# A change to a kernel

A Trainium2 kernel in Tile for eight cores. Each change is traced through the code before it is run; then its result is given, and at the end why.

## The kernel

This version passes the check below. Parts that the changes do not touch are left out, as marked.

~~~python
import numpy as np
import ml_dtypes
import concourse.bass as bass
import concourse.tile as tile
from concourse import mybir
from concourse.kernels.custom_comms.mesh import tile_mesh_allgather_device
BF = mybir.dt.bfloat16
FH = mybir.dt.float16
F32 = mybir.dt.float32
ALU = mybir.AluOpType
ACTF = mybir.ActivationFunctionType
AX = mybir.AxisListType
NEG = -1e38
OFFS = list(range(41)) + [128, 96, 384]
EPS = 1e-5
PW = 424
class Sched:
    def __init__(self, pools):
        self.pools = {k: [0.0] * n for k, n in pools.items()}
        self.eng = {}
        self.ev = {}
        self.tasks = []
        self.end = 0.0
        self.prio = 0
    def spawn(self, gen, prio=None):
        t = [gen, self.prio if prio is None else prio, self.end, None]
        self.step(t)
    def step(self, t):
        try:
            t[3] = next(t[0])
            if t not in self.tasks:
                self.tasks.append(t)
        except StopIteration:
            if t in self.tasks:
                self.tasks.remove(t)
    def done(self, *key):
        self.ev[key] = self.end
    def free(self, pool):
        self.pools[pool].append(self.end)
    def run(self):
# ... lines 41 to 71 left out
def input_shard_spec():
    return {"L0_attn_a_x": (("core_a", "core_b", "hbm"), None, None)}
def V(ap, *dims):
    return bass.AP(ap.tensor, ap.offset, [list(ap.ap[0])] + [list(d) for d in dims])
def const_table():
    t = np.zeros((128, 1024), np.float32)
    p = np.arange(128)
    t[:, 0:128] = np.eye(128)
    t[:, 128:136] = (p[:, None] // 16) == np.arange(8)[None, :]
    t[:, 136:180] = np.where(p[:, None] < np.array(OFFS)[None, :], NEG, 0.0)
    t[:, 180:308] = np.where(np.arange(128)[None, :] > p[:, None], NEG, 0.0)
    t[:, 308:436] = np.where(np.arange(128)[None, :] < p[:, None], NEG, 0.0)
    for r in range(4):
        t[r, 436 + 128 * r:436 + 128 * r + 128] = 1.0
    return t[:, :948].astype(ml_dtypes.bfloat16)
def kernel(tc, ins, outs):
# ... lines 88 to 91 left out
    btab = nc.inline_tensor(np.ascontiguousarray(tab[0:4, 436:]), name="btab")
    with (
# ... lines 94 to 97 left out
        tc.tile_pool(name="dram", bufs=1, space=bass.MemoryType.DRAM) as dp,
# ... lines 99 to 101 left out
def body(tc, nc, ins, out, ctab, btab, wp, rp, bigp, smp, dp):
    pe, dve, act, pool, sp = nc.tensor, nc.vector, nc.scalar, nc.gpsimd, nc.sync
    def W(shape, name, dt=BF, tag=None):
        return wp.tile(shape, dt, name=name, tag=tag or name)
    def R(shape, tag, dt=BF, bufs=2):
        return rp.tile(shape, dt, name=tag, tag=tag, bufs=bufs)
    def big():
        return bigp.tile([128, 1024], F32, name="bigt", tag="bigt")
    S = Sched({"big": 2, "sm": 4, "ffn": 2, "hx": 2, "xn": 3, "xt": 3, "oo": 2, "Pa": 1, "Pb": 2})
    done, free, spawn = S.done, S.free, S.spawn
    def small(dt=F32):
        return smp.tile([128, 512 if dt == F32 else 1024], dt, name="smallt", tag="smallt")
    def mm(o, l, r, start, stop):
        pe.matmul(o, l, r, start=start, stop=stop, skip_group_check=True)
    def row(name, n, dst, eng=sp):
        d = ins[name]
        d = d[tuple(slice(None) for _ in d.shape)]
        eng.dma_start(out=dst, in_=bass.AP(d.tensor, d.offset, [[0, 1], [1, n]]))
    xb = W([128, 4, 256], "xb")
    xin = ins["L0_attn_a_x"][0, :, :].rearrange("(i p) c -> p i c", p=128)
    sp.dma_start(out=xb[:, 0, :], in_=xin[:, 0, :])
    cst = W([128, 436], "cst")
    act.dma_start(out=cst[:], in_=ctab[:, :])
    wqkv = W([128, 2, 768], "wqkv")
    sp.dma_start(out=wqkv[:], in_=ins["L0_attn_a_w_qkv"][:, :].rearrange("(k p) c -> p k c", p=128))
    ident = cst[:, 0:128]
    se = W([44, 16], "se")
    act.dma_start(out=se[:], in_=ins["L0_attn_a_scale_embed"][:, :])
    sp.dma_start(out=xb[:, 1:4, :], in_=xin[:, 1:4, :])
    pb = W([128, 704], "pb")
    pbd = ins["L0_attn_a_pos_bias"][:, :]
    act.dma_start(out=pb[:], in_=bass.AP(pbd.tensor, pbd.offset, [[0, 128], [1, 704]]))
    IB = W([17, 704], "IB")
    sp.dma_start(out=IB[16:17, :], in_=bass.AP(pbd.tensor, pbd.offset, [[0, 1], [1, 704]]))
    gainb = W([128, 16], "gainb")
    gd = ins["L0_attn_a_if_gain"][:]
    sp.dma_start(out=gainb[:], in_=bass.AP(gd.tensor, gd.offset, [[0, 128], [1, 16]]))
    wout = W([128, 2, 256], "wout")
    sp.dma_start(out=wout[:], in_=ins["L0_attn_a_w_out"][:, :].rearrange("(k p) c -> p k c", p=128))
    AT = [W([128, 2688], "AT%d" % i, FH) for i in range(3)]
    AT = AT + [AT[0]]
    dsh = [dp.tile([128, 1168], FH, name="dsh%d" % i) for i in range(4)]
    x2 = [W([128, 256], "x2_%d" % i, F32) for i in range(4)]
    Wn = {}
    for n, k in (("q", 2), ("k", 3)):
        Wn[n] = (x2[k][:].bitcast(BF).rearrange("p (k c) -> p k c", k=2), W([1, 256], "bb" + n))
    for n in "vo":
        Wn[n] = (W([128, 2, 256], "Wb" + n), W([1, 256], "bb" + n))
    encW = W([128, 2, 512], "encW")
    s2cW = W([128, 4, 64], "s2cW")
    We1 = W([65, 8, 256], "We1")
    rW1 = W([65, 64], "rW1")
    rW2 = W([65, 8], "rW2")
    We2 = W([128, 16, 64], "We2")
    c2sW = W([64, 512], "c2sW")
    decW = W([128, 4, 256], "decW")
    encb = W([4, 128], "encb")
    c2sb = W([4, 128], "c2sb")
    be2r = W([1, 512], "be2r")
    decb = W([1, 256], "decb")
    colb = W([64, 1], "colb")
    blk = W([4, 512], "blk")
    lng = W([128, 256], "lng")
    lnb = W([128, 256], "lnb")
    def late_loads():
        yield "S", 0.6, None, 3.0
        sp.dma_start(out=encW[:], in_=ins["L0_ffn_enc_W"][:, :].rearrange("(k p) c -> p k c", p=128))
        yield "S", 0.6, None, 3.0
        sp.dma_start(out=encb[:], in_=ins["L0_ffn_enc_b"][:].rearrange("(k p) -> k p", p=128))
        yield "S", 0.6, None, 3.0
        sp.dma_start(out=blk[:], in_=btab[:, :])
        yield "S", 0.6, None, 3.0
        sp.dma_start(out=s2cW[:], in_=ins["L0_ffn_s2c_W"][:, :].rearrange("(k p) c -> p k c", p=128))
        d = ins["L0_ffn_s2c_b"][:]
        with nc.allow_non_contiguous_dma(reason="tiny"):
            yield "S", 0.6, None, 3.0
            sp.dma_start(out=colb[:], in_=bass.AP(d.tensor, d.offset, [[1, 64], [1, 1]]))
        yield "S", 0.6, None, 3.0
        sp.dma_start(out=We1[0:64, :, :], in_=ins["L0_ffn_We1"][:, :, :].rearrange("e m h -> m e h"))
        yield "S", 0.6, None, 3.0
        row("L0_ffn_be1", 2048, We1[64:65, :, :].rearrange("p e h -> p (e h)"))
        yield "S", 0.6, None, 3.0
        sp.dma_start(out=rW1[0:64, :], in_=ins["L0_ffn_rW1"][:, :])
        yield "S", 0.6, None, 3.0
        row("L0_ffn_rb1", 64, rW1[64:65, :])
        yield "S", 0.6, None, 3.0
        sp.dma_start(out=rW2[0:64, :], in_=ins["L0_ffn_rW2"][:, :])
        yield "S", 0.6, None, 3.0
        row("L0_ffn_rb2", 8, rW2[64:65, :])
        yield "S", 0.6, None, 3.0
        sp.dma_start(out=We2[:], in_=ins["L0_ffn_We2"][:, :, :].rearrange("e (k p) m -> p (e k) m", p=128))
        yield "S", 0.6, None, 3.0
        row("L0_ffn_be2", 512, be2r[:])
        yield "S", 0.6, None, 3.0
        sp.dma_start(out=c2sW[:], in_=ins["L0_ffn_c2s_W"][:, :])
        yield "S", 0.6, None, 3.0
        sp.dma_start(out=c2sb[:], in_=ins["L0_ffn_c2s_b"][:].rearrange("(k p) -> k p", p=128))
        yield "S", 0.6, None, 3.0
        sp.dma_start(out=decW[:], in_=ins["L0_ffn_dec_W"][:, :].rearrange("(k p) c -> p k c", p=128))
        yield "S", 0.6, None, 3.0
        row("L0_ffn_dec_b", 256, decb[:])
        done("loads1")
        for nm, t in (("L0_ffn_ln_g", lng), ("L0_ffn_ln_b", lnb)):
            d = ins[nm][:]
            yield "S", 0.6, None, 3.0
            sp.dma_start(out=t[:], in_=bass.AP(d.tensor, d.offset, [[0, 128], [1, 256]]))
        for n in "qkvo":
            t, b = Wn[n]
            yield "S", 0.6, None, 3.0
            sp.dma_start(out=t if n in "qk" else t[:], in_=ins["L0_attn_b_W" + n][:, :].rearrange("(k p) c -> p k c", p=128))
            yield "S", 0.6, None, 3.0
            row("L0_attn_b_b" + n, 256, b[:])
        done("loads")
    identh = W([128, 128], "identh", FH)
    mhalf = W([128, 1], "mhalf", F32)
    pool.memset(mhalf[:], -0.5)
    dve.tensor_copy(identh[:], ident)
    ones = W([128, 128], "ones")
    blockones = blk[:]
    cmask = cst[:, 180:308]
    cmaskT = cst[:, 308:436]
    xnT = W([128, 2, 608], "xnT", FH)
    qT = W([128, 2, 512], "qT", FH)
    kTe = W([128, 2, 608], "kTe", FH)
    kTo = W([128, 2, 610], "kTo", FH)
    dve.memset(xnT[:, :, 0:96], 0.0)
    dve.memset(kTe[:, :, 0:96], 0.0)
    dve.memset(kTo[:, :, 0:98], 0.0)
    prod = [W([128, 41, PW], "prod%d" % c, FH) for c in range(2)]
    vaug = [W([128, 16, 17], "vaug%d" % i, FH) for i in range(4)]
    v96 = [W([128, 16, 17], "v96_%d" % i, FH) for i in range(4)]
    mT = W([17, 640], "mT")
    cont = [W([65, 128], "cont%d" % i, FH) for i in range(3)]
    rhid = [W([65, 128], "rhid%d" % i, FH) for i in range(2)]
    nmps = [W([128, 4, 4, 32], "nmp%d" % i) for i in range(2)]
    twos = W([1, 1], "twos")
    def memsets_a():
        yield "V", 0.2
        dve.memset(mT[:], 1.0)
        dve.memset(mT[0:16, 512:640], NEG)
        yield "G", 0.6
        for i in range(4):
            pool.memset(vaug[i][:, :, 16:17], 1.0)
            pool.memset(v96[i][:, :, 16:17], 1.0)
        yield "G", 1.2
        pool.memset(AT[0][:].bitcast(F32), 0.0)
        for i in range(4):
            yield "S", 0.6
            sp.dma_start(out=dsh[i][:], in_=AT[0][:, 0:1168])
        for i in range(1, 3):
            yield "G", 1.2
            pool.memset(AT[i][:].bitcast(F32), 0.0)
        done("AT")
        yield "V", 0.2
        dve.memset(ones[:], 1.0)
        dve.memset(twos[:], 2.0)
        yield "G", 0.5
        for t in cont + rhid:
            pool.memset(t[64:65, :], 1.0)
        yield "G", 0.6
        for t in nmps:
            pool.memset(t[:].bitcast(F32), 0.0)
        done("memsets")
    serep = W([44, 8, 16], "serep")
# ... lines 266 to 268 left out
    def weights_a():
        yield "V", 0.2
        dve.tensor_copy(serep[:], V(se[:], [0, 8], [1, 16]))
        yield "P", 0.1, "sm"
        ps = small(BF)
        pe.transpose(ps[:, 0:44], serep[:].rearrange("p a b -> p (a b)"), ident[0:44, 0:44])
        yield "V", 0.6
        dve.tensor_scalar(seT[:], ps[:, 0:44], 0.25, 0.25, ALU.mult, ALU.add)
        free("sm")
        bm = cst[:, 128:136]
        dve.tensor_tensor(Wj[:], V(seT[:], [1, 44], [0, 8]), V(bm, [0, 44], [1, 8]), ALU.mult)
        yield "V", 1.2
        dve.tensor_tensor(BM0[:].rearrange("p (j h) -> p j h", h=16), pb[:].rearrange("p (j h) -> p j h", h=16),
                          V(cst[:, 136:180], [1, 44], [0, 16]), ALU.add)
        dve.tensor_copy(IB[0:16, :].rearrange("p (j h) -> p j h", h=16), V(ident[0:16, 0:16], [0, 44], [1, 16]))
        done("wa")
    cb = W([64, 1], "cb", F32)
    def prep_ffn():
        yield [("loads1",), ("memsets",)]
        yield "P", 0.2, "sm"
        ps = small()
        for k in range(4):
            mm(ps[0:64, 0:1], s2cW[:, k, :], ones[:, 0:1], k == 0, k == 3)
        yield "V", 0.13
        dve.tensor_scalar(cb[:], ps[0:64, 0:1], 0.5, colb[:, 0:1], ALU.mult, ALU.add)
        free("sm")
        done("cb")
        yield "P", 1.1, "sm"
        ps = small()
        for k in range(4):
            mm(ps[0:1, 0:256], ones[:, 0:1], decW[:, k, :], k == 0, False)
        mm(ps[0:1, 0:256], twos[0:1, 0:1], decb[:], False, True)
        yield "V", 0.7
        dve.tensor_copy(drow_hi[:], ps[0:1, 0:256])
        dve.tensor_tensor(drow_lo[:], ps[0:1, 0:256], drow_hi[:], ALU.subtract)
        free("sm")
        done("drow")
    drow_hi = W([1, 256], "drow_hi")
    drow_lo = W([1, 256], "drow_lo")
    Wp = {n: W([128, 2, 16, 32], "Wp" + n) for n in "qk"}
    brow = {n: W([1, 16, 32], "br" + n) for n in "qk"}
    def prep_b():
        yield [("loads",)]
        for n in "qk":
            t = Wp[n]
            yield "G", 0.5
            pool.memset(t[:].bitcast(F32), 0.0)
            src = Wn[n][0].rearrange("p k (h d) -> p k h d", d=16)
            for k in range(2):
                yield "G", 0.34
                pool.tensor_copy(t[:, k, :, 0:16], src[:, k, :, :])
            r = brow[n]
            yield "G", 0.6
            pool.memset(r[:], 0.0)
            pool.tensor_copy(r[:, :, 0:16], Wn[n][1][:].rearrange("p (h d) -> p h d", d=16))
            if n == "k":
                pool.memset(r[:, :, 16:17], 1.0)
        yield "G", 0.3
        for i in range(4):
            pool.memset(vb[i][:, :, 16:17], 1.0)
        done("pb")
    x1 = [W([128, 256], "x1_%d" % i, F32) for i in range(4)]
    x3 = x1
    fin = xb
    def ln_mv(src):
        st = R([128, 6], "lnst", F32, 3)
        dve.bn_stats(st[:], src)
        mv = R([128, 2], "lnmv", F32, 5)
        dve.bn_aggr(mv[:], st[:])
        return mv
    def ln_rs(mv, eps):
        ve = R([128, 1], "lnve", F32, 3)
        pool.tensor_scalar(ve[:], mv[:, 1:2], eps, 1.0, ALU.add, ALU.mult)
        rs = R([128, 1], "lnrs", F32, 5)
        pool.tensor_tensor(rs[:], ve[:], mhalf[:], ALU.pow)
        return rs
    def ln(src, box):
        yield "V", 0.45
        mv = ln_mv(src)
        yield "G", 0.66
        rs = ln_rs(mv, EPS)
        yield "V", 0.32, "xn"
        xn = R([128, 256], "xn", FH, 3)
        dve.tensor_scalar(xn[:], src, mv[:, 0:1], rs[:], ALU.subtract, ALU.mult)
        box.append(xn)
    def transpose2(xn, dst, tok, box=None):
        yield "P", 0.25, "sm xt" if tok == "xn" and dst is None else "sm"
        ps = small(FH)
        for k in range(2):
            pe.transpose(ps[:, 128 * k:128 * k + 128], xn[:, 128 * k:128 * k + 128], identh[:])
        if tok:
            free(tok)
        if dst is None:
            dst = R([128, 2, 128], "fxT", FH, 3)
            box.append(dst)
            dst = dst[:]
        yield "A", 0.27
        act.copy(dst, ps[:, 0:256].rearrange("p (k t) -> p k t", k=2))
        free("sm")
    def a_qkv(i):
        t0 = 128 * i
# ... lines 370 to 375 left out
        ps = small()
# ... lines 377 to 389 left out
        ps = small()
# ... lines 391 to 402 left out
        t0 = 128 * i
# ... lines 404 to 456 left out
    def a_tlayout(i):
        t0 = 128 * i
        p0 = 128 * (i % 3)
        J = 44 if i == 3 else 43
        yield [("prods", i, "V"), ("prods", i, "G"), ("farp", i), ("wa",)]
        yield "P", 3.2, "big"
        ps = big()
# ... lines 464 to 476 left out
        pt = small(BF)
        pe.transpose(pt[0:16, 0:128], nm[:], ident)
        yield "A", 0.16
        act.copy(mT[0:16, t0:t0 + 128], pt[0:16, 0:128])
        free("sm")
        done("mT", i)
    def a_slayout(i):
        s0 = 128 * i
        p0 = 128 * (i % 3)
        yield [("mT", i)] + ([("mT", i + 1)] if i < 3 else [])
        yield "P", 4.2, "big"
        ps = big()
        for b in range(2):
            js = range(0, 32) if b == 0 else range(32, 41)
            first = True
            for jj in js:
                for c in range(2):
                    mm(ps[:, jj * 16 + 8 * c:jj * 16 + 8 * c + 8], prod[c][:, jj, p0 + jj:p0 + jj + 128], Wj[:, jj, :], first, False)
                    first = False
        for jj in range(41):
            mm(ps[:, jj * 16:jj * 16 + 16], mT[:, s0 + jj:s0 + jj + 128], IB[:, jj * 16:jj * 16 + 16], False, True)
        done("sl", i)
        yield "A", 0.6, "Pa"
        P = R([128, 656], "Pa", FH, 1)
        act.activation(P[:], ps[:, 0:656], ACTF.Exp)
        free("big")
        if i == 3:
            yield [("aout", 1)]
        yield [("AT",)]
        yield "S", 2.5, None, 5.0
        d = dsh[i][:]
        sp.dma_start(out=bass.AP(d.tensor, d.offset, [[1168, 128], [1, 656]]), in_=P[:])
        free("Pa")
        for q in range(4):
            sp.dma_start(out=AT[i][32 * q:32 * q + 32, 512 * q:512 * q + 1152],
                         in_=bass.AP(d.tensor, d.offset + 32 * q * 1168, [[1152, 32], [1, 1152]]))
        done("AT", i)
    def a_out(i):
        yield [("AT", i), ("far", i), ("v", i)] + ([("AT", i - 1)] if i else [])
        yield "P", 1.8, "sm"
        o = small()
        for a, w in enumerate(farw[i]):
            mm(o[:, 0:272], ident, w[:].rearrange("p h d -> p (h d)"), a == 0, False)
        for h in range(16):
            mm(o[:, 17 * h:17 * h + 17], V(AT[i][:, h:h + 1], [16, 128]), vaug[i][:, h, :], False, i == 0)
        if i > 0:
            for h in range(16):
                mm(o[0:40, 17 * h:17 * h + 17], V(AT[i - 1][:, 2048 + h:2049 + h], [16, 40]), vaug[i - 1][:, h, :], False, True)
        done("aout", i)
        yield "V", 0.17
# ... lines 527 to 529 left out
        yield "G", 0.17
        pool.tensor_tensor(rl[:], rl[:], gainb[:], ALU.mult)
        yield "V", 0.34, "oo"
        on = R([128, 256], "on", FH, 2)
        dve.tensor_tensor(on[:].rearrange("p (h d) -> p h d", d=16), ov[:, :, 0:16], V(rl[:], [1, 16], [0, 16]), ALU.mult)
        free("sm")
        oT = R([128, 2, 128], "oT", FH, 2)
        yield from transpose2(on, oT[:], None)
        yield "P", 0.5, "sm"
        ps = small()
        for k in range(2):
            mm(ps[:, 0:256], oT[:, k, :], wout[:, k, :], k == 0, k == 1)
        free("oo")
        yield "V", 0.34
        dve.tensor_tensor(x1[i][:], ps[:, 0:256], xb[:, i, :], ALU.add)
        free("sm")
        done("x1", i)
    nf = [0]
    def f_router(ct, rh, key, box):
        yield "P", 0.15, "sm"
        ps = small()
        mm(ps[0:64, 0:128], rW1[:], ct[:], True, True)
        yield "A", 0.16
        act.activation(rh[0:64, :], ps[0:64, 0:128], ACTF.Tanh)
        free("sm")
        yield "P", 0.1, "sm"
        ps = small()
        mm(ps[:, 0:8], rh[:], rW2[:], True, True)
        yield "V", 0.2
        lg = R([128, 8], "lg", F32, 3)
        dve.tensor_copy(lg[:], ps[:, 0:8])
        free("sm")
        m8 = R([128, 8], "m8", F32, 3)
        dve.max(m8[:], lg[:])
        yield "G", 0.15
        nm = R([128, 1], "rnm", F32, 3)
        pool.tensor_scalar(nm[:], m8[:, 0:1], -1.0, 0.0, ALU.mult, ALU.add)
        yield "A", 0.2
        ex = R([128, 8], "rex", F32, 3)
        act.activation(ex[:], lg[:], ACTF.Exp, bias=nm[:])
        yield "V", 0.45
        gm = R([128, 8], "gm", F32, 3)
        gs = R([128, 1], "gs", F32, 3)
        dve.scalar_tensor_tensor(gm[:], lg[:], m8[:, 1:2], ex[:], ALU.is_ge, ALU.mult, accum_out=gs[:])
        gr = R([128, 1], "gr", F32, 3)
        dve.reciprocal(gr[:], gs[:])
        gates = R([128, 8], "gates", F32, 3)
        dve.tensor_scalar(gates[:], gm[:], gr[:], None, ALU.mult)
        box.append(gates)
        done("gates", key)
    def f_relu(bt, h, key, b):
        hf = h[:].rearrange("p a t -> p (a t)")
        if b % 2 == 0:
            yield "A", 0.48
            act.activation(hf, bt[:], ACTF.Relu)
        else:
            yield "V", 0.6
            dve.tensor_scalar(hf, bt[:], 0.0, None, ALU.max)
        free("sm")
        done("relu", key, b)
    def f_xpb(xin, xpb, key):
        yield "G", 0.63
        pool.tensor_tensor(xpb[:], xin, lnb[:], ALU.add)
        done("xpb", key)
    def ffn(xin, xout, wait, key):
        yield [wait, ("loads1",), ("cb",), ("drow",)]
        yield "V", 0.45, "ffn"
        mv = ln_mv(xin)
        yield "G", 0.66
        rs = ln_rs(mv, EPS)
        yield "V", 0.32, "xn"
        xn = R([128, 256], "xn", FH, 3)
        dve.tensor_scalar(xn[:], xin, mv[:, 0:1], rs[:], ALU.subtract, ALU.mult)
        tb = []
        yield from transpose2(xn, None, "xn", tb)
        xt = tb[0]
        yield "P", 1.3, "sm"
        ps = small()
        mm(ps[:], encb[:], blockones, True, False)
        for m in range(4):
            for k in range(2):
                mm(ps[:, 128 * m:128 * m + 128], encW[:, k, 128 * m:128 * m + 128], xt[:, k, :], False, k == 1)
        free("xt")
        yield "A", 0.48
        th = R([128, 4, 128], "th", FH, 2)
        act.activation(th[:].rearrange("p m t -> p (m t)"), ps[:], ACTF.Tanh, scale=0.5)
        free("sm")
        yield "P", 0.45, "sm"
        ps = small()
        for k in range(4):
            mm(ps[0:64, 0:128], s2cW[:, k, :], th[:, k, :], k == 0, k == 3)
        yield "V", 0.26
        ct = cont[nf[0] % 3]
        rh = rhid[nf[0] % 2]
        nf[0] += 1
        dve.tensor_scalar(ct[0:64, :], ps[0:64, 0:128], 0.5, cb[:], ALU.mult, ALU.add)
        free("sm")
        box = []
        spawn(f_router(ct, rh, key, box))
        hs = []
        yield "P", 0.0, "hx"
        for b in range(4):
            yield "P", 0.45, "sm"
            bt = small()
            for a in range(4):
                e, mt = 2 * b + a // 2, a % 2
                mm(bt[:, 128 * a:128 * a + 128], We1[:, e, 128 * mt:128 * mt + 128], ct[:], a == 0, a == 3)
            h = R([128, 4, 128], "hexp", FH, 8)
            hs.append(h)
            spawn(f_relu(bt, h, key, b))
        yield [("relu", key, b) for b in range(4)] + [("gates", key)]
        yield "P", 1.3, "sm"
        eo = small()
        mm(eo[:], ones[0:1, 0:128], be2r[:], True, False)
        for e in range(8):
            for mt in range(2):
                mm(eo[:, 64 * e:64 * e + 64], hs[e // 2][:, 2 * (e % 2) + mt, :], We2[:, 2 * e + mt, :], False, mt == 1)
        free("hx")
        yield "V", 0.6
        ge = R([128, 8, 64], "ge", FH, 2)
        dve.tensor_tensor(ge[:], eo[:].rearrange("p (e m) -> p e m", e=8), V(box[0][:], [1, 8], [0, 64]), ALU.mult)
        free("sm")
        yield "P", 0.85, "sm"
        ps = small()
        for e in range(8):
            mm(ps[0:64, 0:128], ge[:, e, :], ident, e == 0, e == 7)
        yield "A", 0.16
        of = R([64, 128], "of", FH, 3)
        act.copy(of[:], ps[0:64, 0:128])
        free("sm")
        yield "P", 0.85, "sm"
        ps = small()
        mm(ps[:], c2sb[:], blockones, True, False)
        for m in range(4):
            mm(ps[:, 128 * m:128 * m + 128], c2sW[:, 128 * m:128 * m + 128], of[:], False, True)
        yield "A", 0.48
        th2 = R([128, 4, 128], "th2", FH, 2)
        act.activation(th2[:].rearrange("p m t -> p (m t)"), ps[:], ACTF.Tanh, scale=0.5)
        free("sm")
        xpb = R([128, 256], "xpb", F32, 2)
        spawn(f_xpb(xin, xpb, key))
        yield "P", 1.2, "sm"
        ps = small()
        mm(ps[:, 0:256], ones[0:1, 0:128], drow_hi[:], True, False)
        mm(ps[:, 0:256], ones[0:1, 0:128], drow_lo[:], False, False)
        for k in range(4):
            mm(ps[:, 0:256], th2[:, k, :], decW[:, k, :], False, k == 3)
        yield "A", 0.27
        dt_ = R([128, 256], "dth", F32, 2)
        act.activation(dt_[:], ps[:, 0:256], ACTF.Tanh, scale=0.25)
        free("sm")
        yield "V", 0.85
        mv = ln_mv(dt_[:])
        u = R([128, 256], "lnu", F32, 2)
        dve.scalar_tensor_tensor(u[:], dt_[:], mv[:, 0:1], lng[:], ALU.subtract, ALU.mult)
        yield "G", 0.66
        rs = ln_rs(mv, 4 * EPS)
        yield [("xpb", key)]
        yield "V", 0.4
        dve.scalar_tensor_tensor(xout, u[:], rs[:], xpb[:], ALU.mult, ALU.add)
        free("ffn")
        done(*key)
    qTb = W([128, 4, 512], "qTb", FH)
    kTb = W([128, 4, 512], "kTb", FH)
    vb = [W([128, 16, 17], "vb%d" % i, FH) for i in range(4)]
    def b_qkv(i):
        t0 = 128 * i
        yield [("x2", i), ("pb",), ("memsets",)]
        box = []
        yield from ln(x2[i][:], box)
        tb = []
        yield from transpose2(box[0], None, "xn", tb)
        xt = tb[0]
        for n, dst, sc in (("k", kTb, 1.0), ("q", qTb, 0.25)):
            yield "P", 1.3, "sm"
            ps = small()
            wf = Wp[n][:].rearrange("p k h d -> p k (h d)")
            bf = brow[n][:].rearrange("p h d -> p (h d)")
            for g in range(4):
                o = ps[:, 128 * g:128 * g + 128]
                mm(o, bf[:, 128 * g:128 * g + 128], ones[0:1, 0:128], g == 0, False)
                for k in range(2):
                    mm(o, wf[:, k, 128 * g:128 * g + 128], xt[:, k, :], False, k == 1)
            yield "A", 0.48
            act.activation(dst[:, :, t0:t0 + 128], ps[:].rearrange("p (g t) -> p g t", g=4), ACTF.Copy, scale=sc)
            free("sm")
        done("bqk", i)
        yield "P", 0.6, "sm"
        ps = small()
        mm(ps[:, 0:256], ones[0:1, 0:128], Wn["v"][1][:], True, False)
        for k in range(2):
            mm(ps[:, 0:256], xt[:, k, :], Wn["v"][0][:, k, :], False, k == 1)
        free("xt")
        yield "A", 0.27
        act.copy(vb[i][:, :, 0:16], ps[:, 0:256].rearrange("p (h d) -> p h d", d=16))
        free("sm")
        done("bv", i)
    def b_max(i, bt, src, dst, n, L, u):
        yield "V", 0.07 + n * L * 1.04e-3
        dve.tensor_reduce(dst, src, AX.X, ALU.max, negate=True)
        free("big")
        done("bmax", i, u)
    def b_exp(i, bt, pitch, heads, L, u, o, started):
        n = len(heads)
        yield "A", 0.05 + n * L / 1200.0, "Pb"
        Pt = R([128, 1024], "Pb", FH, 2)
        P = Pt[:, 0:n * L].rearrange("p (a l) -> p a l", a=n)
        act.activation(P, V(bt[:], [pitch, n], [1, L]), ACTF.Exp)
        free("big")
        yield "P", 0.04 * n * (i + 1)
        for a, h in enumerate(heads):
            for j in range(i + 1):
                mm(o[:, 17 * h:17 * h + 17], P[:, a, 128 * j:128 * j + 128], vb[j][:, h, :], not started, j == i)
                started.append(1)
        free("Pb")
        done("bav", i, u)
    def b_attn(i):
        t0 = 128 * i
        L = t0 + 128
        nmp = nmps[i % 2]
        pitch = L if i < 2 else 512
        ng = (4, 2, 1, 1)[i]
        units = [(tuple(range(g0, g0 + ng)), (r0, r0 + 1)) for g0 in range(0, 4, ng) for r0 in (0, 2)]
        def masked(bt, n, mask):
            per = 512 // pitch
            for b in range(0, n, per):
                mm(V(bt[:, b * pitch + t0:b * pitch + t0 + 1], [pitch, per], [1, 128]), ident, V(mask, [0, per], [1, 128]), True, False)
        yield [("bqk", k) for k in range(i + 1)] + ([("qaug", i - 2)] if i >= 2 else [])
        n = 2 * ng
        cost = n * 0.107 + n * L / 1200.0 / 2
        for u, (gs, rs) in enumerate(units):
            yield "P", cost, "big"
            bt = big()
            masked(bt, n, cmask)
            for a, g in enumerate(gs):
                for b, r in enumerate(rs):
                    c0 = pitch * (b * len(gs) + a)
                    mm(bt[:, c0:c0 + L], qTb[32 * r:32 * r + 32, g, t0:t0 + 128],
                       kTb[32 * r:32 * r + 32, g, 0:L], False, True)
            if ng > 1:
                src = V(bt[:], [512, 2], [pitch, ng], [1, L])
                dst = V(nmp[:, gs[0], rs[0], 16:17], [32, 2], [128, ng])
            else:
                src = V(bt[:], [pitch, n], [1, L])
                dst = V(nmp[:, gs[0], rs[0], 16:17], [32, n])
            spawn(b_max(i, bt, src, dst, n, L, u))
        yield [("bmax", i, u) for u in range(len(units))]
        yield "P", 0.45, "sm"
        ps = small()
        for g in range(4):
            mm(ps[:, 128 * g:128 * g + 128], nmp[:, g, :, :].rearrange("p r d -> p (r d)"), ident, g == 0, True)
        yield "V", 0.6
        qaug = R([128, 4, 128], "qaug", FH, 2)
        dve.tensor_tensor(qaug[:], ps[:].rearrange("p (g t) -> p g t", g=4), qTb[:, :, t0:t0 + 128], ALU.add)
        free("sm")
        done("qaug", i)
        yield [("bv", k) for k in range(i + 1)]
        o = None
        started = []
        for u, (gs, rs) in enumerate(units):
            if o is None:
                yield "P", 0.0, "sm"
                o = small()
            yield "P", cost, "big"
            bt = big()
            masked(bt, n, cmaskT)
            for a, g in enumerate(gs):
                for j in range(i + 1):
                    for b, r in enumerate(rs):
                        c0 = pitch * (b * len(gs) + a) + 128 * j
                        mm(bt[:, c0:c0 + 128], kTb[32 * r:32 * r + 32, g, 128 * j:128 * j + 128],
                           qaug[32 * r:32 * r + 32, g, :], False, True)
            heads = [4 * g + r for r in rs for g in gs]
            spawn(b_exp(i, bt, pitch, heads, L, u, o, started))
        yield [("bav", i, u) for u in range(len(units))]
        yield "V", 0.17
        ov = o[:, 0:272].rearrange("p (h d) -> p h d", d=17)
        rl = R([128, 16], "rl", F32, 2)
        dve.reciprocal(rl[:], ov[:, :, 16])
        yield "V", 0.34, "oo"
        on = R([128, 256], "on", FH, 2)
        dve.tensor_tensor(on[:].rearrange("p (h d) -> p h d", d=16), ov[:, :, 0:16], V(rl[:], [1, 16], [0, 16]), ALU.mult)
        free("sm")
        oT = R([128, 2, 128], "oT", FH, 2)
        yield from transpose2(on, oT[:], None)
        yield "P", 0.6, "sm"
        ps = small()
        mm(ps[:, 0:256], ones[0:1, 0:128], Wn["o"][1][:], True, False)
        for k in range(2):
            mm(ps[:, 0:256], oT[:, k, :], Wn["o"][0][:, k, :], False, k == 1)
        free("oo")
        yield "V", 0.34
        dve.tensor_tensor(x3[i][:], ps[:, 0:256], x2[i][:], ALU.add)
        free("sm")
        done("x3", i)
    S.end = 3.0
# ... lines 826 to 828 left out
    for i in range(4):
        spawn(a_prods(i, 0, 33, dve, "V"), 5 + i)
        spawn(a_prods(i, 33, 41, pool, "G"), 5 + i)
        spawn(a_tlayout(i), i)
        spawn(a_slayout(i), i)
# ... lines 834 to 838 left out
    for i in range(4):
        spawn(ffn(x1[i][:], x2[i][:], ("x1", i), ("x2", i)), 10 + i)
        spawn(b_qkv(i), 30 + i)
        spawn(b_attn(i), 40 + i)
# ... lines 843 to 847 left out
        sp.dma_start(out=out[r, :, :].rearrange("(i p) c -> p i c", p=128), in_=every[:, r, :].rearrange("p (i c) -> p i c", i=4))
~~~

## The check

Each version is built for the chip and then run in the instruction-level simulator with its race detector on. The run must end, and the outputs must be finite and agree with the reference within bounds. A version can fail by a data race, a semaphore race, a deadlock, NaN or inf, wrong values, a read of memory that it has not written, or a refusal by the build. The simulator fills memory that was never written with NaN and refuses most reads of bytes that still belong to an earlier tile. Tile gives a tile its slot at its first write; tiles of one tag take their slots in the order in which the code first writes them, while other ready work may be reordered; a deadlock over slots is found when the kernel is built.

## Change 1, to the kernel above

~~~diff
--- before.py
+++ after.py
@@ -149,27 +149,27 @@
         Wn[n] = (W([128, 2, 256], "Wb" + n), W([1, 256], "bb" + n))
     encW = W([128, 2, 512], "encW")
     s2cW = W([128, 4, 64], "s2cW")
-    We1 = W([65, 8, 256], "We1")
+    We1 = W([128, 8, 256], "We1")
     rW1 = W([65, 64], "rW1")
     rW2 = W([65, 8], "rW2")
     We2 = W([128, 16, 64], "We2")
-    c2sW = W([64, 512], "c2sW")
+    c2sW = W([128, 512], "c2sW")
     decW = W([128, 4, 256], "decW")
     encb = W([4, 128], "encb")
-    c2sb = W([4, 128], "c2sb")
     be2r = W([1, 512], "be2r")
     decb = W([1, 256], "decb")
     colb = W([64, 1], "colb")
-    blk = W([4, 512], "blk")
     lng = W([128, 256], "lng")
     lnb = W([128, 256], "lnb")
     def late_loads():
+        yield "G", 0.9
+        pool.memset(We1[64:128, :, :].bitcast(F32), 0.0)
+        yield "G", 0.3
+        pool.memset(c2sW[64:128, :].bitcast(F32), 0.0)
         yield "S", 0.6, None, 3.0
         sp.dma_start(out=encW[:], in_=ins["L0_ffn_enc_W"][:, :].rearrange("(k p) c -> p k c", p=128))
         yield "S", 0.6, None, 3.0
         sp.dma_start(out=encb[:], in_=ins["L0_ffn_enc_b"][:].rearrange("(k p) -> k p", p=128))
-        yield "S", 0.6, None, 3.0
-        sp.dma_start(out=blk[:], in_=btab[:, :])
         yield "S", 0.6, None, 3.0
         sp.dma_start(out=s2cW[:], in_=ins["L0_ffn_s2c_W"][:, :].rearrange("(k p) c -> p k c", p=128))
         d = ins["L0_ffn_s2c_b"][:]
@@ -193,9 +193,9 @@
         yield "S", 0.6, None, 3.0
         row("L0_ffn_be2", 512, be2r[:])
         yield "S", 0.6, None, 3.0
-        sp.dma_start(out=c2sW[:], in_=ins["L0_ffn_c2s_W"][:, :])
-        yield "S", 0.6, None, 3.0
-        sp.dma_start(out=c2sb[:], in_=ins["L0_ffn_c2s_b"][:].rearrange("(k p) -> k p", p=128))
+        sp.dma_start(out=c2sW[0:64, :], in_=ins["L0_ffn_c2s_W"][:, :])
+        yield "S", 0.6, None, 3.0
+        row("L0_ffn_c2s_b", 512, c2sW[64:65, :])
         yield "S", 0.6, None, 3.0
         sp.dma_start(out=decW[:], in_=ins["L0_ffn_dec_W"][:, :].rearrange("(k p) c -> p k c", p=128))
         yield "S", 0.6, None, 3.0
@@ -215,11 +215,13 @@
     identh = W([128, 128], "identh", FH)
     mhalf = W([128, 1], "mhalf", F32)
     pool.memset(mhalf[:], -0.5)
+    for i in range(3):
+        pool.memset(AT[i][:].bitcast(F32), 0.0)
+    for i in range(4):
+        sp.dma_start(out=dsh[i][:], in_=AT[0][:, 0:1168])
     dve.tensor_copy(identh[:], ident)
     ones = W([128, 128], "ones")
-    blockones = blk[:]
     cmask = cst[:, 180:308]
-    cmaskT = cst[:, 308:436]
     xnT = W([128, 2, 608], "xnT", FH)
     qT = W([128, 2, 512], "qT", FH)
     kTe = W([128, 2, 608], "kTe", FH)
@@ -231,7 +233,8 @@
     vaug = [W([128, 16, 17], "vaug%d" % i, FH) for i in range(4)]
     v96 = [W([128, 16, 17], "v96_%d" % i, FH) for i in range(4)]
     mT = W([17, 640], "mT")
-    cont = [W([65, 128], "cont%d" % i, FH) for i in range(3)]
+    cont = [W([128, 128], "cont%d" % i, FH) for i in range(3)]
+    ofs = [W([128, 128], "of%d" % i, FH) for i in range(2)]
     rhid = [W([65, 128], "rhid%d" % i, FH) for i in range(2)]
     nmps = [W([128, 4, 4, 32], "nmp%d" % i) for i in range(2)]
     twos = W([1, 1], "twos")
@@ -243,20 +246,13 @@
         for i in range(4):
             pool.memset(vaug[i][:, :, 16:17], 1.0)
             pool.memset(v96[i][:, :, 16:17], 1.0)
-        yield "G", 1.2
-        pool.memset(AT[0][:].bitcast(F32), 0.0)
-        for i in range(4):
-            yield "S", 0.6
-            sp.dma_start(out=dsh[i][:], in_=AT[0][:, 0:1168])
-        for i in range(1, 3):
-            yield "G", 1.2
-            pool.memset(AT[i][:].bitcast(F32), 0.0)
-        done("AT")
         yield "V", 0.2
         dve.memset(ones[:], 1.0)
         dve.memset(twos[:], 2.0)
         yield "G", 0.5
-        for t in cont + rhid:
+        for t in cont + ofs:
+            pool.memset(t[64:128, :], 1.0)
+        for t in rhid:
             pool.memset(t[64:65, :], 1.0)
         yield "G", 0.6
         for t in nmps:
@@ -293,22 +289,33 @@
         dve.tensor_scalar(cb[:], ps[0:64, 0:1], 0.5, colb[:, 0:1], ALU.mult, ALU.add)
         free("sm")
         done("cb")
+        yield "P", 0.1, "sm"
+        ps = small()
+        mm(ps[:, 0:4], encb[:], ident[0:4, 0:4], True, True)
+        yield "V", 0.13
+        dve.tensor_scalar(encbT[:], ps[:, 0:4], 0.5, 0.0, ALU.mult, ALU.add)
+        free("sm")
         yield "P", 1.1, "sm"
         ps = small()
         for k in range(4):
             mm(ps[0:1, 0:256], ones[:, 0:1], decW[:, k, :], k == 0, False)
         mm(ps[0:1, 0:256], twos[0:1, 0:1], decb[:], False, True)
         yield "V", 0.7
-        dve.tensor_copy(drow_hi[:], ps[0:1, 0:256])
-        dve.tensor_tensor(drow_lo[:], ps[0:1, 0:256], drow_hi[:], ALU.subtract)
+        dve.memset(drow[:], 0.0)
+        dve.tensor_copy(drow[0:1, :], ps[0:1, 0:256])
+        dve.tensor_tensor(drow[32:33, :], ps[0:1, 0:256], drow[0:1, :], ALU.subtract)
         free("sm")
         done("drow")
-    drow_hi = W([1, 256], "drow_hi")
-    drow_lo = W([1, 256], "drow_lo")
+    drow = W([33, 256], "drow")
+    encbT = W([128, 4], "encbT", F32)
     Wp = {n: W([128, 2, 16, 32], "Wp" + n) for n in "qk"}
     brow = {n: W([1, 16, 32], "br" + n) for n in "qk"}
+    bcol = {n: W([128, 4], "bcol" + n, F32) for n in "qk"}
+    bvT = W([128, 2], "bvT")
+    bob = W([128, 256], "bob", F32)
+    borow = W([33, 256], "borow")
     def prep_b():
-        yield [("loads",)]
+        yield [("loads",), ("memsets",)]
         for n in "qk":
             t = Wp[n]
             yield "G", 0.5
@@ -316,13 +323,44 @@
             src = Wn[n][0].rearrange("p k (h d) -> p k h d", d=16)
             for k in range(2):
                 yield "G", 0.34
-                pool.tensor_copy(t[:, k, :, 0:16], src[:, k, :, :])
+                pool.tensor_scalar(t[:, k, :, 0:16], src[:, k, :, :], 0.25 if n == "q" else 1.0, 0.0, ALU.mult, ALU.add)
             r = brow[n]
             yield "G", 0.6
             pool.memset(r[:], 0.0)
             pool.tensor_copy(r[:, :, 0:16], Wn[n][1][:].rearrange("p (h d) -> p h d", d=16))
             if n == "k":
                 pool.memset(r[:, :, 16:17], 1.0)
+            yield "P", 0.15, "sm"
+            ps = small()
+            rf = r[:].rearrange("p h d -> p (h d)")
+            for g in range(4):
+                mm(ps[:, g:g + 1], rf[:, 128 * g:128 * g + 128], ones[0:1, 0:1], g == 0, g == 3)
+            yield "V", 0.13
+            dve.tensor_scalar(bcol[n][:], ps[:, 0:4], 0.25 if n == "q" else 1.0, 0.0, ALU.mult, ALU.add)
+            free("sm")
+        yield "P", 0.15, "sm"
+        ps = small()
+        for k in range(2):
+            mm(ps[:, k:k + 1], Wn["v"][1][0:1, 128 * k:128 * k + 128], ones[0:1, 0:1], k == 0, k == 1)
+        yield "V", 0.13
+        dve.tensor_copy(bvT[:], ps[:, 0:2])
+        free("sm")
+        yield "P", 0.6, "sm"
+        ps = small()
+        for k in range(2):
+            mm(ps[0:1, 0:256], bvT[:, k:k + 1], Wn["o"][0][:, k, :], k == 0, False)
+        mm(ps[0:1, 0:256], ones[0:1, 0:1], Wn["o"][1][:], False, True)
+        yield "V", 0.8
+        dve.memset(borow[:], 0.0)
+        dve.tensor_copy(borow[0:1, :], ps[0:1, 0:256])
+        dve.tensor_tensor(borow[32:33, :], ps[0:1, 0:256], borow[0:1, :], ALU.subtract)
+        free("sm")
+        yield "P", 0.3, "sm"
+        ps = small()
+        mm(ps[:, 0:256], ones[0:33, 0:128], borow[:], True, True)
+        yield "V", 0.4
+        dve.tensor_copy(bob[:], ps[:, 0:256])
+        free("sm")
         yield "G", 0.3
         for i in range(4):
             pool.memset(vb[i][:, :, 16:17], 1.0)
@@ -502,7 +540,6 @@
         free("big")
         if i == 3:
             yield [("aout", 1)]
-        yield [("AT",)]
         yield "S", 2.5, None, 5.0
         d = dsh[i][:]
         sp.dma_start(out=bass.AP(d.tensor, d.offset, [[1168, 128], [1, 656]]), in_=P[:])
@@ -544,11 +581,11 @@
         dve.tensor_tensor(x1[i][:], ps[:, 0:256], xb[:, i, :], ALU.add)
         free("sm")
         done("x1", i)
-    nf = [0]
+    nf = [0, 0]
     def f_router(ct, rh, key, box):
         yield "P", 0.15, "sm"
         ps = small()
-        mm(ps[0:64, 0:128], rW1[:], ct[:], True, True)
+        mm(ps[0:64, 0:128], rW1[:], ct[0:65, :], True, True)
         yield "A", 0.16
         act.activation(rh[0:64, :], ps[0:64, 0:128], ACTF.Tanh)
         free("sm")
@@ -603,16 +640,16 @@
         tb = []
         yield from transpose2(xn, None, "xn", tb)
         xt = tb[0]
-        yield "P", 1.3, "sm"
-        ps = small()
-        mm(ps[:], encb[:], blockones, True, False)
+        yield "P", 0.85, "sm"
+        ps = small()
         for m in range(4):
             for k in range(2):
-                mm(ps[:, 128 * m:128 * m + 128], encW[:, k, 128 * m:128 * m + 128], xt[:, k, :], False, k == 1)
+                mm(ps[:, 128 * m:128 * m + 128], encW[:, k, 128 * m:128 * m + 128], xt[:, k, :], m == 0 and k == 0, k == 1)
         free("xt")
-        yield "A", 0.48
+        yield "A", 0.65
         th = R([128, 4, 128], "th", FH, 2)
-        act.activation(th[:].rearrange("p m t -> p (m t)"), ps[:], ACTF.Tanh, scale=0.5)
+        for m in range(4):
+            act.activation(th[:, m, :], ps[:, 128 * m:128 * m + 128], ACTF.Tanh, bias=encbT[:, m:m + 1], scale=0.5)
         free("sm")
         yield "P", 0.45, "sm"
         ps = small()
@@ -649,29 +686,31 @@
         ge = R([128, 8, 64], "ge", FH, 2)
         dve.tensor_tensor(ge[:], eo[:].rearrange("p (e m) -> p e m", e=8), V(box[0][:], [1, 8], [0, 64]), ALU.mult)
         free("sm")
-        yield "P", 0.85, "sm"
-        ps = small()
-        for e in range(8):
-            mm(ps[0:64, 0:128], ge[:, e, :], ident, e == 0, e == 7)
+        yield "V", 0.45
+        gf = ge[:].rearrange("p e m -> p (e m)")
+        for n in (256, 128, 64):
+            dve.tensor_tensor(gf[:, 0:n], gf[:, 0:n], gf[:, n:2 * n], ALU.add)
+        yield "P", 0.11, "sm"
+        ps = small()
+        mm(ps[0:64, 0:128], ge[:, 0, :], ident, True, True)
         yield "A", 0.16
-        of = R([64, 128], "of", FH, 3)
-        act.copy(of[:], ps[0:64, 0:128])
-        free("sm")
-        yield "P", 0.85, "sm"
-        ps = small()
-        mm(ps[:], c2sb[:], blockones, True, False)
+        of = ofs[nf[1] % 2]
+        nf[1] += 1
+        act.copy(of[0:64, :], ps[0:64, 0:128])
+        free("sm")
+        yield "P", 0.45, "sm"
+        ps = small()
         for m in range(4):
-            mm(ps[:, 128 * m:128 * m + 128], c2sW[:, 128 * m:128 * m + 128], of[:], False, True)
+            mm(ps[:, 128 * m:128 * m + 128], c2sW[:, 128 * m:128 * m + 128], of[:], m == 0, m == 3)
         yield "A", 0.48
         th2 = R([128, 4, 128], "th2", FH, 2)
         act.activation(th2[:].rearrange("p m t -> p (m t)"), ps[:], ACTF.Tanh, scale=0.5)
         free("sm")
         xpb = R([128, 256], "xpb", F32, 2)
         spawn(f_xpb(xin, xpb, key))
-        yield "P", 1.2, "sm"
-        ps = small()
-        mm(ps[:, 0:256], ones[0:1, 0:128], drow_hi[:], True, False)
-        mm(ps[:, 0:256], ones[0:1, 0:128], drow_lo[:], False, False)
+        yield "P", 1.0, "sm"
+        ps = small()
+        mm(ps[:, 0:256], ones[0:33, 0:128], drow[:], True, False)
         for k in range(4):
             mm(ps[:, 0:256], th2[:, k, :], decW[:, k, :], False, k == 3)
         yield "A", 0.27
@@ -700,30 +739,30 @@
         tb = []
         yield from transpose2(box[0], None, "xn", tb)
         xt = tb[0]
-        for n, dst, sc in (("k", kTb, 1.0), ("q", qTb, 0.25)):
-            yield "P", 1.3, "sm"
+        for n, dst in (("k", kTb), ("q", qTb)):
+            yield "P", 0.85, "sm"
             ps = small()
             wf = Wp[n][:].rearrange("p k h d -> p k (h d)")
-            bf = brow[n][:].rearrange("p h d -> p (h d)")
             for g in range(4):
-                o = ps[:, 128 * g:128 * g + 128]
-                mm(o, bf[:, 128 * g:128 * g + 128], ones[0:1, 0:128], g == 0, False)
                 for k in range(2):
-                    mm(o, wf[:, k, 128 * g:128 * g + 128], xt[:, k, :], False, k == 1)
-            yield "A", 0.48
-            act.activation(dst[:, :, t0:t0 + 128], ps[:].rearrange("p (g t) -> p g t", g=4), ACTF.Copy, scale=sc)
+                    mm(ps[:, 128 * g:128 * g + 128], wf[:, k, 128 * g:128 * g + 128], xt[:, k, :], g == 0 and k == 0, k == 1)
+            yield "V", 0.6
+            dve.tensor_tensor(dst[:, :, t0:t0 + 128], ps[:].rearrange("p (g t) -> p g t", g=4),
+                              V(bcol[n][:], [1, 4], [0, 128]), ALU.add)
             free("sm")
         done("bqk", i)
-        yield "P", 0.6, "sm"
-        ps = small()
-        mm(ps[:, 0:256], ones[0:1, 0:128], Wn["v"][1][:], True, False)
+        yield "P", 0.45, "sm"
+        ps = small()
         for k in range(2):
-            mm(ps[:, 0:256], xt[:, k, :], Wn["v"][0][:, k, :], False, k == 1)
+            mm(ps[:, 0:256], xt[:, k, :], Wn["v"][0][:, k, :], k == 0, k == 1)
         free("xt")
         yield "A", 0.27
         act.copy(vb[i][:, :, 0:16], ps[:, 0:256].rearrange("p (h d) -> p h d", d=16))
         free("sm")
         done("bv", i)
+        yield "G", 0.63
+        pool.tensor_tensor(x2[i][:], x2[i][:], bob[:], ALU.add)
+        done("x2b", i)
     def b_max(i, bt, src, dst, n, L, u):
         yield "V", 0.07 + n * L * 1.04e-3
         dve.tensor_reduce(dst, src, AX.X, ALU.max, negate=True)
@@ -736,6 +775,9 @@
         P = Pt[:, 0:n * L].rearrange("p (a l) -> p a l", a=n)
         act.activation(P, V(bt[:], [pitch, n], [1, L]), ACTF.Exp)
         free("big")
+        yield "G", 0.1 + n * 0.12
+        Pd = P[:, :, 128 * i:128 * i + 128]
+        pool.affine_select(Pd, Pd, [[0, n], [1, 128]], ALU.is_ge, 0.0, base=0, channel_multiplier=-1)
         yield "P", 0.04 * n * (i + 1)
         for a, h in enumerate(heads):
             for j in range(i + 1):
@@ -756,9 +798,9 @@
                 mm(V(bt[:, b * pitch + t0:b * pitch + t0 + 1], [pitch, per], [1, 128]), ident, V(mask, [0, per], [1, 128]), True, False)
         yield [("bqk", k) for k in range(i + 1)] + ([("qaug", i - 2)] if i >= 2 else [])
         n = 2 * ng
-        cost = n * 0.107 + n * L / 1200.0 / 2
+        cost = n * L / 1200.0 / 2
         for u, (gs, rs) in enumerate(units):
-            yield "P", cost, "big"
+            yield "P", cost + n * 0.107, "big"
             bt = big()
             masked(bt, n, cmask)
             for a, g in enumerate(gs):
@@ -792,13 +834,12 @@
                 o = small()
             yield "P", cost, "big"
             bt = big()
-            masked(bt, n, cmaskT)
             for a, g in enumerate(gs):
                 for j in range(i + 1):
                     for b, r in enumerate(rs):
                         c0 = pitch * (b * len(gs) + a) + 128 * j
                         mm(bt[:, c0:c0 + 128], kTb[32 * r:32 * r + 32, g, 128 * j:128 * j + 128],
-                           qaug[32 * r:32 * r + 32, g, :], False, True)
+                           qaug[32 * r:32 * r + 32, g, :], a == 0 and j == 0, True)
             heads = [4 * g + r for r in rs for g in gs]
             spawn(b_exp(i, bt, pitch, heads, L, u, o, started))
         yield [("bav", i, u) for u in range(len(units))]
@@ -812,11 +853,11 @@
         free("sm")
         oT = R([128, 2, 128], "oT", FH, 2)
         yield from transpose2(on, oT[:], None)
-        yield "P", 0.6, "sm"
-        ps = small()
-        mm(ps[:, 0:256], ones[0:1, 0:128], Wn["o"][1][:], True, False)
+        yield [("x2b", i)]
+        yield "P", 0.45, "sm"
+        ps = small()
         for k in range(2):
-            mm(ps[:, 0:256], oT[:, k, :], Wn["o"][0][:, k, :], False, k == 1)
+            mm(ps[:, 0:256], oT[:, k, :], Wn["o"][0][:, k, :], k == 0, k == 1)
         free("oo")
         yield "V", 0.34
         dve.tensor_tensor(x3[i][:], ps[:, 0:256], x2[i][:], ALU.add)
~~~

### Trace

1. Hunks in order.
 - `We1`, `c2sW` grow to 128 rows. `c2sb`, `blk` go. Pool memsets rows 64:128 of both.
 - `c2s_b` is loaded into row 64 of `c2sW`.
 - AT memsets and the `dsh` fills move to the top of `body`. `done("AT")` and its wait go.
 - `cont` becomes 128 rows, `ofs` (2 tiles) replaces tag `of`, and `cmaskT` and `blockones` go.
 - `prep_ffn`: `encbT` is added, and `drow` [33,256] replaces two rows.
 - `prep_b`: waits for memsets, scales Wq by 0.25, and builds `bcol`, `bvT`, `borow`, `bob`.
 - `ffn`: encoder bias through ACT, a `ge` tree on DVE, one transpose matmul, bias rows folded in.
 - `b_qkv`: bias added on DVE, no v bias, `x2 += bob`.
 - `b_exp`: Pool `affine_select`. `b_attn` second pass: no mask matmul, new start flags, and a wait on `x2b`.

2. Folded bias rows. `pool.memset(We1[64:128, :, :].bitcast(F32), 0.0)` is emitted before `row("L0_ffn_be1", 2048, We1[64:65...])` in one generator, so the DMA is the later write and Tile orders the overlap. Rows 0:64 come from `We1[0:64...]`. All 128 rows are therefore written. `cont` rows 64:128 are 1.0, and the contraction gives W·c + 1·b + 63 zeros. For `c2sW`: rows 0:64 by DMA, 64 by `row`, 65:127 zero; `of[64:128]` is 1.0 and `act.copy(of[0:64, :], ...)` fills the rest. Could a NaN sit in rows 65:127? The memsets cover them, and `ffn` waits for `loads1` and, through `cb`, for `memsets`. The router uses `ct[0:65, :]` against 65 rows of `rW1`, so shapes agree.

3. `ofs` reuse. ffn calls 0,1,2 take tiles 0,1,0. Call 2 writes rows 0:64 of tile 0 after call 0's c2s matmuls in code order; Tile adds the WAR edge, and rows 64:128 persist. Closed.

4. c2s flags: `m == 0, m == 3`. `ps` is 512 fp32, one 2 KiB bank. The first matmul clears all four quadrants' bits, and m=1..3 find clear bits at their columns and overwrite, as the Trainium skill (PSUM) states for later groups in one bank. The same holds for the encoder: m=0,k=0 starts; m=0,k=1 adds; m=1,k=0 overwrites; m=1,k=1 adds; last is m=3,k=1. `b_qkv` has the same form with g.

5. `encbT`. `mm(ps[:, 0:4], encb[:], ident[0:4, 0:4])` gives out[p,k] = encb[k,p]. It is scaled by 0.5. ACT computes func(scale·in+bias) = tanh(0.5x + 0.5b), equal to the former tanh(0.5(x+b)). Who writes it before the first read? It is emitted before `done("drow")`, on which every ffn waits. The name is assigned before `prep_ffn` is first resumed past its wait.

6. `drow`. DVE memset of 33 rows, copy to row 0, then `dve.tensor_tensor(drow[32:33, :], ps[0:1, 0:256], drow[0:1, :], ALU.subtract)`. One input is PSUM, one SBUF, both at partition 0; the output starts at a quadrant edge, 32. The two-SBUF-input hang condition of the Trainium skill (VectorE) needs two SBUF tensor inputs in different quadrants, which is absent. `ones[0:33, 0:128]` times `drow` gives hi + 31 zeros + lo. `borow` repeats this.

7. `ge` tree. n=256 adds experts 4–7 to 0–3, n=128 adds 2,3 to 0,1, n=64 adds 1 to 0. Inputs and output coincide exactly at `gf[:, 0:n]` and the second input is disjoint, so no shifted overlap arises. The sum lies in `ge[:, 0, :]`, which the single matmul transposes to [64,128]. fp16 rounding of three adds is about 1e-3 relative. The values stay well inside fp16 range.

8. `AT` move. Three Pool memsets and four DMAs now precede everything else that touches AT in code order. `a_slayout` writes `dsh[i]` and AT later, and Tile orders both against the fills. The printed wait `yield [("AT",)]` is deleted with its `done`. Would another waiter on `("AT",)` hang? `a_out` waits on `("AT", i)`, a different key. The bodies of `a_far`, `a_prods` and `a_qkv` are left out and are not guessed at.

9. `prep_b`. Wq sits in `x2[2]`, Wk in `x2[3]`. Now a P and a V step lie between the q copy and the k copy. Could `ffn` 3 overwrite `x2[3]` first? Its `xout` write is that generator's very last step, and the "ffn" count of 2 makes the third and fourth ffn start only after an earlier one ends; `prep_b` needs `loads`, `memsets` and a few short steps. Its spawn priority is left out, so nothing printed shows a swap.

10. `bcol`. With K=1, `rf[:,128g:128g+128]` times `ones[0:1,0:1]` puts the row in column g, partitions 32r+d. For k, d=16 holds 1.0, so kTb row 16 is 1 and carries the -max that `qaug` adds. For q, both weights (`0.25`, exact in bf16) and bias are scaled, replacing the former ACT scale. `V(bcol[n][:], [1, 4], [0, 128])` matches [128,4,128]. DVE has one PSUM and one SBUF input.

11. v bias. Softmax rows sum to 1, so dropping bv from v shifts the output by bv·Wo. `bvT` holds bv as columns; `ps[0:1,0:256]` sums two bvT·Wo products plus bo; `bob` broadcasts hi+lo. `x2[i] += bob` is emitted in `b_qkv` after `ln` has read `x2[i]`, and `b_attn` waits for `("x2b", i)` before its residual add. `pb` is done after `bob`, and `b_qkv` waits for `pb`. Does the wait while holding "oo" form a cycle? `b_qkv` takes no "oo" at that point, so no.

12. Second-pass start flags: `a == 0 and j == 0`. i=0: pitch 128, ng 4; b=0 starts at column 0 (bank 0), b=1 at column 512 (bank 1); a=1..3 fall in the same banks without start. i=1: pitch 256, ng 2; c0 = 0 and 512, then j=1 at 128 and 640, a=1 at 256 and 768. i=3: pitch 512, one head per bank, j=0..3 fill 0..511. One start per bank, always first there. Row tiles: bank 0 gets only r0, bank 1 only r0+1, so no two row tiles share a bank. Every column that Exp reads is written (n·L).

13. `affine_select`. `bt` has keys on partitions and queries on columns, since lhsT is kTb. The value is l − p, kept where ≥ 0: query ≥ key. The removed `cmaskT` set NEG where column < p, the same set. `Pd` is the block j=i of each head, and blocks j<i need no mask. P is SBUF fp16, legal for Pool. It lies between Exp and the matmuls in code order, on one tile. "Pb" is freed after the matmuls.

14. Overflow. Exp now runs on future keys, where the subtracted max is only causal. Does fp16 overflow? That needs a score 11 above the causal max. Scores come from normalised inputs and a 1/4 scale over 16 dims, so gaps that large are not expected, yet the weight sizes are not printed. An inf would be replaced by 0.0 before the matmul, though it would exist in P.

15. Space, per partition: new drow 512, bob 1024, borow 512, ofs 512 and about 52 more; gone blk 1024, drow_hi/lo 1024, c2sb 256, three `of` slots 768. The total falls.

16. Weighing: no certain fault was found. The riskiest new access is the unmasked Exp with the select after it, closed by `pool.affine_select(Pd, Pd, ...)` standing before the matmuls and by modest scores. Remaining doubt is the unprinted waiters on `("AT",)` and the weight scale. The forecast is a pass.

Verdict before the run: it passes the check (chance of passing: 77 in 100).

### Result

The version produced NaN or inf.

~~~text
concourse.bass_interp.WorkerFailure: Worker process crashed during simulation: 1 (exit code 1), 2 (exit code 1), 3 (exit code 1), 4 (exit code 1), 5 (exit code 1), 6 (exit code 1), 7 (exit code 1), 8 (exit code 1)
Worker 1 raised bass_rust.NonfiniteError: Pb_2412 has 1068 nonfinite elements, 0.8148193359375%
(The other workers' errors are in this exception's `raised`, and on stderr.)
~~~

## Trying a fix

Step 14 raised this fault: Pb_2412, the fp16 Exp output, has 1068 of 131072 elements nonfinite (0.8148%), before `pool.affine_select`. The unmasked future scores must be bounded before Exp; a clamp of the diagonal blocks at 8.0 does so without `cmaskT` or coarser P.

~~~diff
--- before.py
+++ after.py
@@ -771,4 +771,7 @@
     def b_exp(i, bt, pitch, heads, L, u, o, started):
         n = len(heads)
+        yield "V", 0.13 + n * 0.134
+        bd = V(bt[:, 128 * i:128 * i + 1], [pitch, n], [1, 128])
+        dve.tensor_scalar(bd, bd, 8.0, None, ALU.min)
         yield "A", 0.05 + n * L / 1200.0, "Pb"
         Pt = R([128, 1024], "Pb", FH, 2)
~~~

Future keys lie only in block j=i, so every masked score is now at most 8 and Exp gives at most about 2981 in fp16. Causal scores exceed zero only by the bf16 rounding of the maximum, far below 8, so they stay unchanged. The clamp writes fp32 in place in PSUM and takes no new space. It holds "big" one step longer, but its release still precedes reuse. A value fault hidden behind the overflow remains the main risk. Chance of passing: 85 in 100.

The patched version passed the check.

The run confirms that bounding the diagonal scores before the Exp removes the overflow; the patched version was not run on a chip. The run does not test the limit 8.0 against any other. The patch cures the fault that the check reports, keeps the select and leaves the second pass without its mask matmul. As long as causal scores stay below 8, the clamp changes only elements that the select then replaces with 0.0, so it serves the check and changes no output. It costs one added DVE pass over PSUM per unit, between the score matmuls and the Exp. `masked(bt, n, cmaskT)` before the Exp is another place.

## Why change 1 failed

Deciding rule: the check can fail on a nonfinite element in a tile on the way, as here in `Pb_2412`, even one replaced later, and float16 ends at 65504. Before the change the mask matmul added -1e38 to future keys, so the Exp gave 0 there.

On a chip, by the code, the select overwrites the masked elements with 0.0 before any matmul reads them (not run), so only the checker objects.

The trace in hindsight. Step 14 asked the right question and even wrote that an inf "would exist in P", yet held that "gaps that large are not expected" although "the weight sizes are not printed". The check can fail on NaN or inf on the way, not only in outputs, so the later select could not settle it. The printed code showed an unbounded exponent: `cmask` in the max pass and none in the second pass. Early queries are the most exposed: query 0's max is over a single key. Step 16 again let the select close it.

Step 13 is right about which elements survive, but only about those. Step 9 asks only about `x2[3]`, though the added wait on `memsets` can also delay the q copy out of `x2[2]`; its argument from the "ffn" count covers both. The patched version has the same lines and passed, which shows no fault there. Step 15's sums hold: 2612 bytes added, 3072 gone.

To carry over. When a mask moves from before an Exp to after it, check whether the subtracted maximum, or a clamp, still bounds every element that the Exp writes, in the output dtype, since this check can fail on an inf that is later overwritten.
